# A change to a kernel

A Trainium2 kernel in raw Bass. Each change is traced through the code before it is run; then its result is given, and at the end why.

## The inputs

From the reference program:

~~~python
kernel_name = 'mk_gnn_preln_d4_gnn_r8_50d02f'
~~~

The reference program's inputs, by name, type and shape:

~~~text
x: float32 [12500, 32]
src: int32 [200000]
dst: int32 [200000]
edge_attr_3: float32 [200000, 3]
edge_weight: float32 [200000]
L1_gnn_stn1_w: float32 [125, 1, 64]
L1_gnn_stn1_b: float32 [64]
L1_gnn_stn2_w: float32 [125, 64, 64]
L1_gnn_stn2_b: float32 [64]
L1_gnn_stn3_w: float32 [64, 64]
L1_gnn_stn3_b: float32 [64]
L1_gnn_stn4_w: float32 [64, 3]
L1_gnn_stn4_b: float32 [3]
L1_gnn_conv_w: float32 [125, 32, 32]
L1_gnn_conv_b: float32 [32]
L3_gnn_W_gat: float32 [32, 128]
L3_gnn_attn_l: float32 [4, 32]
L3_gnn_attn_r: float32 [4, 32]
L3_gnn_W_ih: float32 [96, 128]
L3_gnn_W_hh: float32 [96, 32]
L3_gnn_b_ih: float32 [96]
L3_gnn_b_hh: float32 [96]
~~~

## The kernel

This version passes the check below. Parts that the changes do not touch are left out, as marked.

~~~python
from contextlib import ExitStack
import concourse.bass as bass
from concourse import mybir
F32 = mybir.dt.float32
I32 = mybir.dt.int32
BF16 = mybir.dt.bfloat16
ALU = mybir.AluOpType
ACT = mybir.ActivationFunctionType
AX = mybir.AxisListType.X
P = 128
N = 12500
E = 200000
D = 32
NB = -(-N // P)
NP = NB * P
L = 1568
SC = 16
SN = L // SC
NBIN = NB + 1
CH = 8
RING = 4
T = 1664
NC = T // CH
NI = NC // RING
ROWS = (NC + 1) * CH * P
WA, WB = 8, 4
PIECE = NC // 8
PT = PIECE * CH
FULL = E // L
# ... lines 30 to 35 stand in the diff
    def __init__(self, nc, name):
        self.nc, self.name, self.stack, self.sems = nc, name, ExitStack(), []
    def sb(self, name, shape, dt=F32):
        return self.stack.enter_context(self.nc.sbuf_tensor(f"{self.name}_{name}", shape, dt))
    def ps(self, name, shape, dt=F32):
        return self.stack.enter_context(self.nc.psum_tensor(f"{self.name}_{name}", shape, dt))
# ... lines 42 to 53 left out
def at(ap, k):
# ... lines 55 to 57 left out
    return ap[bass.ds(k, 1)].rearrange(f"a {' '.join(names)} -> (a {names[0]}) {' '.join(names[1:])}")
def part(tile, k, size):
    return tile[:, bass.ds(k * size, size)]
# ... lines 61 to 69 left out
def constants(nc, k):
    with Phase(nc, "cst") as ph:
        made = ph.sem("made")
        raw = ph.sb("raw", [P, T], I32)
        with nc.Block() as block:
            @block.gpsimd
            def _(pool):
                pool.iota(raw[:, :], pattern=[[1, T]], base=0, channel_multiplier=0).then_inc(made, 1)
                pool.iota(k["part_i"][:, :], pattern=[[0, 1]], base=0, channel_multiplier=1).then_inc(made, 1)
                pool.memset(k["ident"][:, :], 0.0).then_inc(made, 1)
# ... lines 80 to 92 left out
                dve.tensor_copy(k["ident_b"][:, :], k["ident"][:, :])
# ... lines 94 to 107 left out
def layernorm_relu(nc, name, xs, hs, table, width=D):
# ... lines 109 to 142 left out
def sort_edges(nc, name, k, key, fields, rec, W, beside=None):
    with Phase(nc, name) as ph:
        recs = ph.sb("recs", [P, L, W])
        blk = ph.sb("blk", [P, L])
        onehot = ph.sb("onehot", [P, 2, SC, NBIN], BF16)
# ... lines 148 to 154 left out
def count_edges(nc, name, k, key, fields, rec, W, recs, blk, onehot, base, step_blk, hist, rank, total):
    with Phase(nc, name) as ph:
# ... lines 157 to 200 left out
        with nc.Block() as block:
            @block.scalar
            def _(act):
                def body(i):
                    for q in range(2):
                        wait(act, hot[q], i)
                        act.activation(step_blk[:, q], part(blk, i * 2 + q, SC), ACT.Copy).then_inc(taken[q], 1)
# ... lines 208 to 220 left out
            def _(pe):
                def step(i, first, last):
                    for q in range(2):
                        pe.wait_ge(hot[q], i + 1)
                        for j in range(SC):
                            ins = pe.matmul(hist[0:NBIN, 0:1], onehot[:, q, j, :], k["ones_b"][:, 0:1],
                                            start=first and q == 0 and j == 0, stop=last and q == 1 and j == SC - 1,
                                            skip_group_check=True)
                        ins.then_inc(counted[q], 1)
# ... lines 230 to 237 left out
        with nc.Block() as block:
            @block.vector
            def _(dve):
# ... lines 241 to 271 left out
                dve.tensor_scalar(spread[0:NB, :], k["iota"][0:NB, :], small[0:NB, 2:3], None,
                                  ALU.is_ge).then_inc(ended_ready, 1)
# ... lines 274 to 276 left out
            def _(pe):
                pe.wait_ge(tiles_ready, 1)
                pe.matmul(rank[0][0:NBIN, 0:1], k["before"][0:NBIN, 0:NBIN], tiles, start=True,
                          stop=True).then_inc(start_found, 1)
# ... lines 281 to 289 left out
                ins.then_inc(keep_found, 1)
# ... lines 291 to 294 left out
                ins.then_inc(ended_found, 1)
def place_edges(nc, name, k, rec, W, recs, blk, onehot, base, step_blk, hist, rank, total, beside):
    with Phase(nc, name) as ph:
# ... lines 298 to 306 left out
        G = SC // 4
        step_taken, step_filled, step_hot, step_ranked, step_placed, scattered = (
            [ph.sem(f"{n}{q}") for q in range(2)] for n in ("st", "sf", "sh", "sr", "sp", "sc"))
        with nc.Block() as block:
            @block.scalar
            def _(act):
                def body(i):
                    done, gone = snap(act, i + 1), snap(act, i * (16 * SC))
                    for q in range(2):
                        wait(act, step_placed[q], i)
                        act.activation(step_blk[:, q], part(blk, i * 2 + q, SC), ACT.Copy).then_inc(step_taken[q], 1)
                        wait(act, scattered[q], gone)
                        act.activation(step_rec[:, q], part(recs, i * 2 + q, SC), ACT.Copy).then_inc(step_filled[q], 1)
# ... lines 320 to 364 left out
            def _(pe):
                def body(i):
                    done = snap(pe, i + 1)
                    for q in range(2):
# ... lines 369 to 389 left out
                        ins.then_inc(step_ranked[q], 1)
# ... lines 391 to 412 left out
class TablesBeside:
# ... lines 414 to 416 left out
        self.k, self.src, self.K, self.weights, self.tables = k, src, K, weights, tables
        self.plane, self.n = 25 * F, 125 * F // self.PIECE_COLS
    def reserve(self, ph, bank):
        n = self.n
        self.taken = ph.sb("taken", [P, 1, self.K])
        self.turned = ph.sb("turned", [P, P])
        self.product = ph.sb("product", [P, 5 * self.plane])
        self.bank, self.z_ps = bank, [ph.ps(f"z{b}", [P, 512]) for b in range(2)]
        self.copied, self.transposed, self.moved = (ph.sem(n) for n in ("copied", "transposed", "moved"))
        self.made, self.read = ([ph.sem(f"{name}{g}") for g in range(n)] for name in ("made", "read"))
        self.stored = [ph.sem(f"stored{a}") for a in range(5)]
    def take(self, act, pieces, before, after):
        for g in pieces:
# ... lines 430 to 434 left out
            act.activation(self.product[:, o:o + self.PIECE_COLS], self.z_ps[g % 2][:, 0:self.PIECE_COLS],
                           ACT.Copy).then_inc(self.read[g], 1)
    def scalar(self, act, i, q):
        before, after = snap(act, i * 2 + q), snap(act, i * 2 + (q + 1))
        wait(act, self.transposed, before)
        act.activation(self.taken[:, :, :], self.src[:, bass.ds(i * 2 + q, 1), 0:self.K], ACT.Copy).then_inc(self.copied, 1)
# ... lines 441 to 444 left out
        act.activation(self.turned[0:self.K, :], self.bank[0:self.K, 0:P], ACT.Copy).then_inc(self.moved, 1)
# ... lines 446 to 448 left out
    def turn(self, pe, i, q):
        pe.wait_ge(self.copied, snap(pe, i * 2 + (q + 1)))
        wait(pe, self.moved, snap(pe, i * 2 + q))
        pe.nop(nofuse=True)
        pe.transpose(self.bank[0:self.K, 0:P], self.taken[:, 0, :], self.k["ident"][:, :]).then_inc(self.transposed, 1)
    def multiply(self, pe, i, q):
        before, after = snap(pe, i * 2 + q), snap(pe, i * 2 + (q + 1))
# ... lines 456 to 474 left out
R2 = dict(lo=0, keep=8, idx=(16, 24), w=32, words=96)
R3 = dict(lo=0, keep=8, idx=(16,), w=24, words=88)
# ... lines 477 to 493 left out
    dve.tensor_tensor(s["w2"][:, :, :, 1], s["pos"][:, :, :], s["cell"][:, :, :], ALU.subtract)
    dve.drain()
    dve.tensor_scalar(s["w2"][:, :, :, 0], s["w2"][:, :, :, 1], -1.0, 1.0, ALU.mult, ALU.add)
    dve.drain()
    dve.tensor_tensor(s["bc"][:, :, :, :], s["w2"][:, :, 1, :].unsqueeze(3).to_broadcast([P, PT, 2, 2]),
                      s["w2"][:, :, 2, :].unsqueeze(2).to_broadcast([P, PT, 2, 2]), ALU.mult)
    dve.drain()
def prepare_by_source(nc, k, rec, r1, r2):
    with Phase(nc, "pa") as ph:
# ... lines 503 to 506 left out
        odd, even, w_a, t0, t1, t2 = (ph.sb(n, [P, PT]) for n in ("odd", "even", "w_a", "t0", "t1", "t2"))
        ends = ph.sb("ends", [P, PT, 2])
        corners = ph.sb("corners", [P, PT, 2, 4])
# ... lines 510 to 516 left out
        with nc.Block() as block:
# ... lines 518 to 526 left out
            def _(dve):
                def body(i):
                    for q in range(2):
# ... lines 530 to 539 left out
                        w2 = s["w2"][:, :, :, :].rearrange("p t a w -> p (t a) w")
# ... lines 541 to 548 left out
                        ia, ib, ic = (s["cell"][:, :, n] for n in range(3))
# ... lines 550 to 574 left out
                        for o, t, rows in zip(R2["idx"], (t0, t1), (75.0, 50.0)):
                            dve.scalar_tensor_tensor(two[:, q, :, o:o + CH].bitcast(I32), by_chunk(col), rows, by_chunk(t[:, :]),
                                                     ALU.mult, ALU.add)
                        dve.tensor_copy(one[:, q, :, R1["col"]:R1["col"] + CH].bitcast(I32), by_chunk(col))
                        for dst, rr in ((one[:, q], R1), (two[:, q], R2)):
                            dve.tensor_copy(dst[:, :, rr["lo"]:rr["lo"] + CH], by_chunk(lo))
                            dve.tensor_copy(dst[:, :, rr["keep"]:rr["keep"] + CH], by_chunk(part(k["keep"], n, PT)))
# ... lines 582 to 584 left out
            def _(act):
                def body(i):
                    for q in range(2):
                        n = i * 2 + q
                        act.wait_ge(computed[q], i + 1)
                        act.activation(one[:, q, :, R1["hats"]:], knots[:, :, :].rearrange("p (c t) n -> p c (t n)", t=CH * 3), ACT.Copy)
                        act.activation(two[:, q, :, R2["w"]:], corners[:, :, :, :].rearrange("p (c t) a w -> p c (t a w)", t=CH), ACT.Copy)
# ... lines 592 to 595 left out
                looped(act, NC // PIECE // 2, body)
                for q in range(2):
                    act.wait_ge(stored[q], 32 * (NC // PIECE // 2))
def prepare_moved(nc, k, r1, moved, r3):
    with Phase(nc, "pm") as ph:
# ... lines 601 to 608 stand in the diff
        with nc.Block() as block:
            @block.sync
            def _(sp):
                def body(i):
                    for q in range(2):
# ... lines 614 to 619 left out
            def _(dve):
                def body(i):
                    for q in range(2):
                        n = i * 2 + q
                        dve.wait_ge(loaded[q], snap(dve, (i + 1) * 32))
                        if q:
                            dve.wait_ge(packed[0], i + 1)
                        else:
# ... lines 628 to 644 stand in the diff
                looped(dve, NC // PIECE // 2, body)
            @block.scalar
            def _(act):
                def body(i):
                    for q in range(2):
                        n = i * 2 + q
                        act.wait_ge(computed[q], i + 1)
                        act.activation(out[:, q, :, R3["w"]:], corners[:, :, :, :].rearrange("p (c t) a w -> p c (t a w)", t=CH), ACT.Copy)
                        act.drain().then_inc(packed[q], 1)
                        act.wait_ge(packed[q], i + 1)
                        act.dma_start(piece_of(r3, n), out[:, q]).then_inc(stored[q], 16)
# ... lines 656 to 658 left out
def prepare_by_target(nc, k, rec, r4):
    with Phase(nc, "pb") as ph:
        r = ph.sb("r", [P, PT, WB])
        out = ph.sb("out", [P, PIECE, R4["words"]])
        loaded, packed, stored = (ph.sem(n) for n in ("loaded", "packed", "stored"))
        rec3 = rec.rearrange("(c p t) w -> c p (t w)", p=P, t=CH)
# ... lines 665 to 711 left out
def segment_pass(nc, name, k, rec, r, gathers, outs, products, prepare=None, weigh=None, scale=None):
    words, ng = r["words"], len(gathers)
    with Phase(nc, name) as ph:
        recs = ph.sb("recs", [P, RING, words])
        rows = [ph.sb(f"rows{n}", [P, RING, CH, run]) for n, (_, _, run) in enumerate(gathers)]
        onehot = ph.sb("onehot", [P, 2, CH, P])
# ... lines 718 to 723 left out
        with nc.Block() as block:
            @block.sync
            def _(sp):
                def load(c, q, m):
                    wait(sp, chained[q], c(1, m - 1))
                    sp.dma_start(recs[:, q, :], at(rec, chunk(c, q, m))).then_inc(loaded[q], 16)
# ... lines 730 to 780 left out
            def _(pe):
                def multiply(c, q, m):
# ... lines 783 to 786 left out
                    for j in range(CH):
                        for out, operands in enumerate(products([t[:, q, j] for t in rows], q % 2, j, extra)):
                            for a, rhs in enumerate(operands):
                                ins = pe.matmul(sums[out](q % 2, j), onehot[:, q % 2, j, :], rhs,
                                                start=a == 0, stop=a == len(operands) - 1)
                    ins.then_inc(summed[q], 1)
                stages(pe, [(0, multiply)])
            @block.scalar
            def _(act):
                def store(c, q, m):
                    act.wait_ge(chained[q], c(1, m))
                    for t, (w, dram) in zip(carried, outs):
                        act.dma_start(at(dram, chunk(c, q, m)), t[:, q % 2].rearrange("p j w -> p (j w)")).then_inc(stored[q], 16)
# ... lines 800 to 804 left out
def block_sums(nc, name, k, results):
    READ = 28
    LAST_ROW = (NC - 1) * CH * P + CH - 1
    with Phase(nc, name) as ph:
        got = [ph.sem(f"got{n}") for n in range(3)]
        by_row = [bass.AP(dram.tensor, dram.offset, [[w, LAST_ROW + 1], [CH * w, P], [1, w]]) for w, dram, _ in results]
        def read(eng, n):
            with eng.Fori(n * READ, (n + 1) * READ) as b:
                row = eng.value_load(k["last"][0:1, bass.ds(b, 1)], min_val=0, max_val=LAST_ROW)
                for rows, (_, _, tile) in zip(by_row, results):
                    eng.dma_start(tile[:, bass.ds(b, 1), :].rearrange("p b w -> p (b w)"), at(rows, row)).then_inc(got[n], 16)
            eng.wait_ge(got[n], 16 * READ * len(results))
        with nc.Block() as block:
# ... lines 818 to 824 left out
            def _(pool):
                for w, dram, tile in results:
                    rows = dram.rearrange("c p (j w) -> (c p j) w", w=w)
                    for b in range(2 * READ, NB):
                        pool.indirect_dma_start(out=tile[:, b, :], out_offset=None, in_=rows,
# ... lines 830 to 850 stand in the diff
    per = 512 // M
    with Phase(nc, name) as ph:
        taken = ph.sb("taken", [P, 2, G, K])
        turned = ph.sb("turned", [P, 2, G * P])
        t_ps = [[ph.ps(f"t{r}{n}", [P, 512]) for n in range(2)] for r in range(2)]
        o_ps = [[ph.ps(f"o{r}{n}", [P, 512]) for n in range(-(-G // per))] for r in range(2)]
        copied, transposed, moved, multiplied, out_copied = (
            [ph.sem(f"{n}{r}") for r in range(2)] for n in ("copied", "transposed", "moved", "multiplied", "out_copied"))
        with nc.Block() as block:
            @block.scalar
            def _(act):
                def take(r, i):
                    wait(act, transposed[r], i)
                    act.activation(taken[:, r], part(src, i * 2 + r, G)[:, :, 0:K], ACT.Copy).then_inc(copied[r], 1)
                def copy_out(r, i):
                    act.wait_ge(multiplied[r], snap(act, i + 1))
                    for n, o in enumerate(o_ps[r]):
                        g = min(per, G - n * per)
                        act.activation(dst[:, bass.ds((i * 2 + r) * G + n * per, g), :],
                                       o[:, 0:g * M].rearrange("p (g m) -> p g m", m=M), ACT.Copy)
# ... lines 871 to 890 left out
            def _(pe):
                def transpose(r, i):
                    pe.wait_ge(copied[r], snap(pe, i + 1))
                    wait(pe, moved[r], i)
                    pe.nop(nofuse=True)
                    for g in range(G):
                        ins = pe.transpose(t_ps[r][g // 4][0:K, (g % 4) * P:(g % 4 + 1) * P], taken[:, r, g, :], k["ident"][:, :])
                    ins.then_inc(transposed[r], 1)
                def multiply(r, i):
                    pe.wait_ge(moved[r], snap(pe, i + 1))
                    wait(pe, out_copied[r], i)
                    for g in range(G):
                        ins = pe.matmul(o_ps[r][g // per][:, (g % per) * M:(g % per + 1) * M],
                                        turned[0:K, r, g * P:(g + 1) * P], weights, start=True, stop=True)
                    ins.then_inc(multiplied[r], 1)
# ... lines 906 to 916 left out
def turn_blocks(nc, name, k, src, K, blocks, dst):
    with Phase(nc, name) as ph:
        taken = ph.sb("taken", [P, 2, 4, K])
        t_ps = [ph.ps(f"t{r}", [P, 512]) for r in range(2)]
        copied, transposed, moved = ([ph.sem(f"{n}{r}") for r in range(2)] for n in ("copied", "transposed", "moved"))
        with nc.Block() as block:
            @block.scalar
            def _(act):
                def body(i):
                    for r in range(2):
                        wait(act, transposed[r], i)
                        act.activation(taken[:, r], part(src, i * 2 + r, 4), ACT.Copy).then_inc(copied[r], 1)
                looped(act, blocks // 8, body)
            @block.vector
            def _(dve):
                def body(i):
                    done = snap(dve, i + 1)
                    for r in range(2):
                        dve.wait_ge(transposed[r], done)
                        dve.tensor_copy(dst[0:K, bass.ds((i * 2 + r) * (4 * P), 4 * P)], t_ps[r][0:K, :]).then_inc(moved[r], 1)
                looped(dve, blocks // 8, body)
            @block.tensor
            def _(pe):
                def body(i):
                    done = snap(pe, i + 1)
                    for r in range(2):
                        pe.wait_ge(copied[r], done)
                        wait(pe, moved[r], i)
                        pe.nop(nofuse=True)
                        for g in range(4):
                            ins = pe.transpose(t_ps[r][0:K, g * P:(g + 1) * P], taken[:, r, g, :], k["ident"][:, :])
                        ins.then_inc(transposed[r], 1)
                looped(pe, blocks // 8, body)
def elu(nc, name, h, scale=None, bias=None):
    M = h.shape[2]
# ... lines 952 to 977 left out
def load(nc, name, pairs):
    with Phase(nc, name) as ph:
        moved = ph.sem("moved")
        with nc.Block() as block:
            @block.sync
            def _(sp):
                with nc.allow_non_contiguous_dma(reason="small transposed weights"):
                    for dst, src in pairs:
                        sp.dma_start(dst, src).then_inc(moved, 16)
                sp.wait_ge(moved, 16 * len(pairs))
# ... lines 988 to 994 left out
def by_tile(nc, name, k, table, w, spread):
    with Phase(nc, name) as ph:
        rows = ph.sb("rows", [P, T // P, P * w], BF16)
        got, stored = ph.sem("got"), ph.sem("stored")
        blocks = table.rearrange("(b p) w -> b (p w)", p=P)
        with nc.Block() as block:
            @block.gpsimd
            def _(pool):
                for n in range(T // P):
                    pool.indirect_dma_start(out=rows[:, n, :], out_offset=None, in_=blocks,
                                            in_offset=bass.IndirectOffsetOnAxis(ap=k["tile_block"][:, n:n + 1], axis=0)
                                            ).then_inc(got, 16)
            @block.sync
            def _(sp):
                sp.wait_ge(got, 16 * (T // P))
                sp.dma_start(spread.rearrange("(n p) w -> p n w", p=P), rows[:, :, :]).then_inc(stored, 16)
                sp.wait_ge(stored, 16)
def turn_steps(ph, k, recs, lo, loaded, per_load, users_done, onehot, turned, t_ps, hot, transposed, copied):
    def make_hot(dve):
        def step(c, q, m):
# ... lines 1015 to 1017 left out
            for j in range(CH):
                dve.tensor_scalar(onehot[:, q % 2, j, :], k["iota"][:, 0:P], recs[:, q, lo + j:lo + j + 1], None, ALU.is_equal)
            dve.drain().then_inc(hot[q], 1)
        return step
    def transpose(pe):
        def step(c, q, m):
            free, n = two_before(q, m)
# ... lines 1025 to 1031 stand in the diff
        def step(c, q, m):
# ... lines 1033 to 1046 stand in the diff
        raw = ph.sb("raw", [P, RING, CH, WA])
        tabs = ph.sb("tabs", [P, RING, CH, 3 * W], BF16)
# ... lines 1049 to 1057 stand in the diff
        z = [ph.sb(f"z{r}", [P, weights.shape[1]]) for r in range(2)]
        picked, z_stored = ([ph.sem(f"{n}{r}") for r in range(2)] for n in ("picked", "z_stored"))
        z_made, z_read = ([[ph.sem(f"{n}{q}{g}") for g in range(GROUPS)] for q in range(RING)] for n in ("z_made", "z_read"))
        loaded, gathered, hot, transposed, copied, looked, finished, stored = (
            ph.ring(n) for n in ("ld", "ga", "ho", "tr", "co", "lo", "fi", "st"))
        make_hot, transpose, copy = turn_steps(ph, k, recs, R1["lo"], loaded, 48, finished, onehot, turned, t_ps,
                                               hot, transposed, copied)
        rec3 = rec.rearrange("(c p t) w -> c p (t w)", p=P, t=CH)
        spread4 = spread.rearrange("(c t) (n w) -> c n t w", t=CH, w=3 * W)
        with nc.Block() as block:
            @block.sync
            def _(sp):
                def step(c, q, m):
# ... lines 1071 to 1075 left out
                def store_z(c, q, m):
                    if q % 2:
                        sp.wait_ge(z_read[q][GROUPS - 1], c(1, m))
                        sp.dma_start(at(z_table, c.i * 2 + (q // 2 + 2 * (m - 1))), z[q // 2][:, :]).then_inc(z_stored[q // 2], 16)
                stages(sp, [(0, step), (2, store_z)])
# ... lines 1081 to 1083 left out
            def _(pool):
                def step(c, q, m):
# ... lines 1086 to 1096 left out
            def _(dve):
# ... lines 1098 to 1110 left out
                def pick(c, q, m):
                    if q % 2 == 0:
                        wait(dve, z_made[q + 1][GROUPS - 1], c(1, m - 1))
                        dve.tensor_copy(operand[0:K, q // 2, :],
                                        turned_src[0:K, bass.ds((c.i * 2 + q // 2) * P, P)]).then_inc(picked[q // 2], 1)
                stages(dve, [(0, pick), (0, make_hot(dve)), (1, finish)])
            @block.tensor
            def _(pe):
                def look_up(c, q, m):
                    free, n = two_before(q, m)
                    pe.wait_ge(copied[q], c(1, m))
                    pe.wait_ge(loaded[q], c(48, m))
                    wait(pe, finished[free], c(1, n))
                    for j in range(CH):
                        ins = pe.matmul(l_ps[q % 2][:, j * 3 * W:(j + 1) * 3 * W], turned[:, q % 2, j * P:(j + 1) * P], tabs[:, q, j, :],
                                        start=True, stop=True)
                    ins.then_inc(looked[q], 1)
                def multiply(c, q, m):
                    if q % 2 == 0:
                        pe.wait_ge(picked[q // 2], c(1, m))
                    for g in range(GROUPS):
                        if g >= 2:
                            pe.wait_ge(z_read[q][g - 2], c(1, m))
                        else:
                            wait(pe, z_read[(q + 3) % RING][GROUPS - 2 + g], c(1, m if q else m - 1))
                        o = ((q % 2) * GROUPS + g) * PIECE_Z
                        pe.matmul(z_ps[g % 2][:, 0:PIECE_Z], operand[0:K, q // 2, :], weights[:, o:o + PIECE_Z],
                                  start=True, stop=True).then_inc(z_made[q][g], 1)
                stages(pe, [(0, transpose(pe)), (1, look_up), (0, multiply)])
            @block.scalar
            def _(act):
                def store(c, q, m):
                    act.wait_ge(finished[q], c(1, m))
                    act.dma_start(at(moved, chunk(c, q, m)), out[:, q % 2].rearrange("p t w -> p (t w)")).then_inc(stored[q], 16)
                def take(c, q, m):
                    if q % 2 == 0:
                        wait(act, z_stored[q // 2], c(16, m - 1))
                    for g in range(GROUPS):
                        act.wait_ge(z_made[q][g], c(1, m))
                        o = ((q % 2) * GROUPS + g) * PIECE_Z
                        act.activation(z[q // 2][:, o:o + PIECE_Z], z_ps[g % 2][:, 0:PIECE_Z], ACT.Copy).then_inc(z_read[q][g], 1)
                stages(act, [(0, copy(act)), (1, store), (0, take)])
                for q in range(RING):
                    act.wait_ge(stored[q], 16 * NI)
def max_pass(nc, k, r4, table, kept_rows, maxima):
    W = D + 4
    HALF = CH // 2
    with Phase(nc, "mx") as ph:
        recs = ph.sb("recs", [P, RING, R4["words"]])
        rows = ph.sb("rows", [P, RING, CH, W])
# ... lines 1161 to 1164 left out
        banks = [ph.ps(f"s{n}", [P, 512]) for n in range(CH)]
# ... lines 1166 to 1169 left out
        with nc.Block() as block:
            @block.sync
            def _(sp):
                def step(c, q, m):
                    wait(sp, chained[q], c(1, m - 1))
                    sp.dma_start(recs[:, q, :], at(r4, chunk(c, q, m))).then_inc(loaded[q], 16)
                def keep_rows(c, q, m):
                    sp.wait_ge(gathered[q], c(16 * CH, m))
                    sp.dma_start(at(kept_rows, chunk(c, q, m)), rows[:, q].rearrange("p j w -> p (j w)")).then_inc(rows_stored[q], 16)
                stages(sp, [(0, step), (2, keep_rows)])
# ... lines 1180 to 1182 left out
            def _(pool):
                def step(c, q, m):
# ... lines 1185 to 1195 left out
            def _(dve):
# ... lines 1197 to 1206 left out
                def chain(c, q, m):
                    free, n = two_before(q, m)
                    dve.tensor_scalar(drop[:, :], recs[:, q, R4["keep"]:R4["keep"] + CH], -1.0, NEG, ALU.add, ALU.mult)
                    for h in range(2):
                        dve.wait_ge(scored[q][h], c(1, m))
                        for j in range(HALF * h, HALF * (h + 1)):
                            ins = dve.tensor_reduce(tile_max[:, j, :], banks[j][:, :].rearrange("p (h e) -> p h e", e=P), axis=AX, op=ALU.max)
                        ins.then_inc(reduced[q][h], 1)
# ... lines 1215 to 1224 left out
            def _(pe):
                def score(c, q, m):
# ... lines 1227 to 1229 left out
                    for h in range(2):
                        wait(pe, reduced[free][h], c(1, n))
                        for j in range(HALF * h, HALF * (h + 1)):
                            pe.matmul(banks[j][:, :], other[:, q % 2, j, :], k["ident_b"][:, :].unsqueeze(1).to_broadcast([P, 4, P]),
                                      start=True, stop=False, skip_group_check=True)
                            for head in range(4):
                                ins = pe.matmul(banks[j][:, head * P:(head + 1) * P],
                                                rows[:, q, j, D + head:D + head + 1].to_broadcast([P, P]), k["ident"][:, :],
                                                start=False, stop=head == 3, skip_group_check=True)
                        ins.then_inc(scored[q][h], 1)
# ... lines 1240 to 1248 left out
def attention_pass(nc, k, r4, kept_rows, spread, result):
    W, OUT = 8, 4 * D + 4
    with Phase(nc, "at") as ph:
        recs = ph.sb("recs", [P, RING, R4["words"]])
        rows = ph.sb("rows", [P, RING, CH, D + 4])
        tabs = ph.sb("tabs", [P, RING, CH, 3 * W], BF16)
        own = ph.sb("own", [P, CH, W])
        onehot = ph.sb("onehot", [P, RING, CH, P])
        turned = ph.sb("turned", [P, 2, CH * P], BF16)
# ... lines 1258 to 1260 left out
        t_ps = [ph.ps(f"t{b}", [P, 512]) for b in range(2)]
        s_ps = [[ph.ps(f"s{r}{b}", [P, 512]) for b in range(3)] for r in range(2)]
        l_ps = [s[2][:, 512 - CH * 3 * W:512] for s in s_ps]
        loaded, hot, transposed, copied, looked, scored, powered, built, summed, chained, stored = (
# ... lines 1265 to 1268 left out
        with nc.Block() as block:
            @block.sync
            def _(sp):
                def step(c, q, m):
# ... lines 1273 to 1275 left out
                    sp.dma_start(rows[:, q].rearrange("p j w -> p (j w)"), at(kept_rows, n)).then_inc(loaded[q], 16)
# ... lines 1277 to 1290 left out
            def _(dve):
# ... lines 1292 to 1305 left out
                def weigh(c, q, m):
# ... lines 1307 to 1325 left out
            def _(pe):
                def transpose(c, q, m):
                    before, n = one_before(q, m)
                    pe.wait_ge(hot[q], c(1, m))
                    wait(pe, copied[before], c(1, n))
                    for j in range(CH):
                        ins = pe.transpose(t_ps[j // 4][:, (j % 4) * P:(j % 4 + 1) * P], onehot[:, q, j, :], k["ident"][:, :])
                    ins.then_inc(transposed[q], 1)
                def look_up(c, q, m):
                    free, n = two_before(q, m)
                    pe.wait_ge(copied[q], c(1, m))
                    wait(pe, chained[free], c(1, n))
                    for j in range(CH):
                        ins = pe.matmul(l_ps[q % 2][:, j * 3 * W:(j + 1) * 3 * W], turned[:, q % 2, j * P:(j + 1) * P], tabs[:, q, j, :],
                                        start=True, stop=True)
                    ins.then_inc(looked[q], 1)
                def multiply(c, q, m):
# ... lines 1343 to 1345 left out
                    for j in range(CH):
                        ins = pe.matmul(s_ps[q % 2][j // 3][:, (j % 3) * OUT:(j % 3 + 1) * OUT], onehot[:, q, j, :],
                                        weighted[:, q % 2, j, :], start=True, stop=True)
                    ins.then_inc(summed[q], 1)
                stages(pe, [(2, multiply), (1, look_up), (0, transpose)])
            @block.scalar
            def _(act):
                def copy(c, q, m):
# ... lines 1354 to 1356 left out
                    for b in range(2):
                        act.activation(turned[:, q % 2, b * 4 * P:(b + 1) * 4 * P], t_ps[b][:, :], ACT.Copy)
                    act.drain().then_inc(copied[q], 1)
# ... lines 1360 to 1370 left out
def spline_gnn(nc, x, src, dst, edge_attr, edge_weight, stn1_w, stn1_b, stn2_w, stn2_b, stn3_w, stn3_b, stn4_w, stn4_b,
               conv_w, conv_b, w_gat, attn_l, attn_r, w_ih, w_hh, b_ih, b_hh, out):
    def dram(name, shape, dt=F32):
        return nc.dram_tensor(name, shape, dt, kind="Internal").ap()
    rec_src, rec_dst = dram("rec_src", [ROWS, WA]), dram("rec_dst", [ROWS, WB])
    r1, r2, r3, r4 = (dram(f"r{n}", [NC, P, r["words"]]) for n, r in enumerate((R1, R2, R3, R4), 1))
    h_table = dram("h_table", [NP, D])
# ... lines 1378 to 1384 stand in the diff
    q_table, kept_rows = dram("q_table", [NP, D + 4]), dram("kept_rows", [NC, P, CH * (D + 4)])
    maxima = dram("maxima", [NC, P, CH * 4])
    m_parts, m_spread = dram("m_parts", [NP, 24], BF16), dram("m_spread", [T, P * 24], BF16)
    sums_att = dram("sums_att", [NC, P, CH * 132])
    with ExitStack() as whole:
        def sb(name, shape, dt=F32):
            return whole.enter_context(nc.sbuf_tensor(name, shape, dt))
        k = {"iota": sb("iota", [P, T]), "part": sb("part", [P, 1]), "part_i": sb("part_i", [P, 1], I32),
             "ident": sb("ident", [P, P]), "before": sb("before", [P, P]), "ident_b": sb("ident_b", [P, P], BF16),
             "before_b": sb("before_b", [P, P], BF16), "ones": sb("ones", [P, P]), "ones_b": sb("ones_b", [P, P], BF16),
             "keep": sb("keep", [P, T]), "last": sb("last", [P, NB], I32), "tile_block": sb("tile_block", [P, T // P], I32)}
        xs, hs_padded = sb("xs", [P, NB, D]), sb("hs", [P, NZ, D])
        hs = hs_padded[:, 0:NB, :]
        degree = sb("degree", [P, NB])
        def add_to_x(name, sums, scale=None, bias=None):
            def work(dve):
                if scale is not None:
                    dve.tensor_tensor(sums[:, :, :], sums[:, :, :], scale.unsqueeze(2).to_broadcast([P, NB, D]), ALU.mult)
                    dve.drain()
                if bias is not None:
                    dve.tensor_tensor(sums[:, :, :], sums[:, :, :], bias.unsqueeze(1).to_broadcast([P, NB, D]), ALU.add)
# ... lines 1406 to 1415 left out
        def knot_products(ph):
            bc = ph.sb("bc", [P, CH, 5, 5])
# ... lines 1418 to 1430 left out
        segment_pass(nc, "p1", k, r1, R1, [(h_table, R1["col"], D)], [(D, sums_d), (126, sums_knots)],
                     lambda rows, r, j, extra: [[rows[0]], [extra["knots"][:, r, j, :]]], prepare=knot_products)
        with Phase(nc, "tables") as ph:
            h1 = ph.sb("h1", [P, NB, 64])
            with Phase(nc, "first") as ph1:
                knots, sums = ph1.sb("knots", [P, NB, 126]), ph1.sb("sums", [P, NB, D])
                w1, b1 = ph1.sb("w1", [125, 64]), ph1.sb("b1", [P, 64])
                load(nc, "lw1", [(w1[:, :], stn1_w), (b1[:, :], stn1_b.partition_broadcast(P))])
# ... lines 1439 to 1445 left out
                transform(nc, "t1", k, knots, 125, w1[:, :], 64, h1)
                elu(nc, "e1", h1, degree[:, :], b1[:, :])
            layernorm_relu(nc, "ln1", xs, hs, None)
            w2 = ph.sb("w2", [64, 125 * 64])
            load(nc, "lw2", [(w2[:, :].rearrange("i (n o) -> i n o", o=64), stn2_w.rearrange("n i o -> i n o"))])
            sort_edges(nc, "sb", by_dst, dst, [(src, 1, I32), (edge_weight, 1, F32)], rec_dst, WB,
                       TablesBeside(k, h1, 64, w2, 64, [
                           ((0, 2, 4), z_even.rearrange("(b p a m) f -> b p a (m f)", p=P, a=3, m=25)),
# ... lines 1454 to 1460 stand in the diff
            w3, w4 = ph.sb("w3", [64, 64]), ph.sb("w4", [64, 4])
            on_vector(nc, "w40", lambda dve: dve.memset(w4[:, :], 0.0))
            load(nc, "lw3", [(b2[:, :], stn2_b.partition_broadcast(P)), (b3[:, :], stn3_b.partition_broadcast(P)),
                             (b4[:, :], stn4_b.partition_broadcast(P)), (w3[:, :], stn3_w), (w4[:, 0:3], stn4_w)])
            with Phase(nc, "pairs") as ph1:
                pairs = ph1.sb("pairs", [P, NB, 128])
                block_sums(nc, "bs2", k, [(128, sums_pairs, pairs)])
                on_vector(nc, "pair", lambda dve: dve.tensor_tensor(h2[:, :, :], pairs[:, :, 0:64], pairs[:, :, 64:], ALU.add))
# ... lines 1469 to 1472 left out
            on_vector(nc, "t4b", lambda dve: dve.tensor_tensor(t[:, :, 0:3], t[:, :, 0:3],
                                                               b4[:, :].unsqueeze(1).to_broadcast([P, NB, 3]), ALU.add))
            rest, parts = ph.sb("rest", [P, NB, 4]), ph.sb("parts", [P, NB, 3, 4], BF16)
            on_vector(nc, "tp", lambda dve: split_parts(dve, t[:, :, :], rest[:, :, :], parts))
            load(nc, "st4", [(t_table.rearrange("(b p) w -> p b w", p=P), t[:, :, :]),
# ... lines 1478 to 1491 stand in the diff
            block_sums(nc, "bs3", k, [(4 * D, sums_pairs, quads)])
            def fold_quads(dve):
                dve.tensor_tensor(quads[:, :, 0:2 * D], quads[:, :, 0:2 * D], quads[:, :, 2 * D:], ALU.add)
                dve.drain()
                dve.tensor_tensor(sums[:, :, :], quads[:, :, 0:D], quads[:, :, D:2 * D], ALU.add)
# ... lines 1497 to 1499 left out
        segment_pass(nc, "p2", by_dst, r4, R4, [(h_table, R4["col"], D)], [(D, sums_d)],
                     lambda rows, r, j, extra: [[rows[0]]], scale=R4["w"])
# ... lines 1502 to 1506 left out
        with Phase(nc, "heads") as ph:
# ... lines 1508 to 1510 left out
            load(nc, "lg", [(gat[:, :], w_gat), (attn[:, 0, :], attn_l.partition_broadcast(D)),
# ... lines 1512 to 1563 left out
def fold_heads(nc, gat_t, ih_t, from_heads):
    with Phase(nc, "fh") as ph:
        ps, done = ph.ps("ps", [P, 512]), ph.sem("done")
        with nc.Block() as block:
            @block.tensor
            def _(pe):
                pe.matmul(ps[:, 0:3 * D], gat_t[:, :], ih_t[:, :], start=True, stop=True).then_inc(done, 1)
# ... lines 1571 to 1624 left out
~~~

## The check

Each version is built for the chip and then run in the instruction-level simulator with its race detector on. The run must end, and the outputs must be finite and agree with the reference within bounds. A version can fail by a data race, a semaphore race, a deadlock, NaN or inf, wrong values, a read of memory that it has not written, or a refusal by the build. The simulator fills memory that was never written with NaN and refuses most reads of bytes that still belong to an earlier tile.

## Change 1, to the kernel above

~~~diff
--- before.py
+++ after.py
@@ -30,6 +30,7 @@
 REST = E - FULL * L
 LASTN = N - (NB - 1) * P
 NEG = float(2.0 ** 100)
+KW = 2 * 25 * 3
 NZ = 2 * NI
 assert P * L >= E and L % SC == 0 and T >= NB + E / P and NC % RING == 0 and NC % 8 == 0 and NZ >= NB and NZ % 8 == 0 and SN == NB and NB % 14 == 0
 class Phase:
@@ -601,8 +602,8 @@
         old = ph.sb("old", [P, 2, PIECE, 24])
         u = ph.sb("u", [P, 2, PIECE, CH * 3])
         s = cells(ph)
-        t0 = ph.sb("t0", [P, PT])
-        corners = ph.sb("corners", [P, PT, 2, 4])
+        t0, t1 = ph.sb("t0", [P, PT]), ph.sb("t1", [P, PT])
+        corners = ph.sb("corners", [P, PT, 4, 2])
         out = ph.sb("out", [P, 2, PIECE, R3["words"]])
         loaded, computed, packed, stored = (
             [ph.sem(f"{n}{q}") for q in range(2)] for n in ("loaded", "computed", "packed", "stored"))
@@ -628,17 +629,20 @@
                             wait(dve, packed[1], i)
                         wait(dve, stored[q], snap(dve, i * 16))
                         spline_cells(dve, u[:, q, :, :].rearrange("p c (t a) -> p (c t) a", a=3), s)
-                        dve.tensor_tensor(corners[:, :, :, :], s["w2"][:, :, 0, :].unsqueeze(3).to_broadcast([P, PT, 2, 4]),
-                                          s["bc"][:, :, :, :].rearrange("p t b c -> p t (b c)").unsqueeze(2).to_broadcast([P, PT, 2, 4]),
+                        dve.tensor_tensor(corners[:, :, :, :], s["w2"][:, :, 0, :].unsqueeze(2).to_broadcast([P, PT, 4, 2]),
+                                          s["bc"][:, :, :, :].rearrange("p t b c -> p t (b c)").unsqueeze(3).to_broadcast([P, PT, 4, 2]),
                                           ALU.mult)
                         ia, ib, ic = (s["cell"][:, :, n] for n in range(3))
                         dve.scalar_tensor_tensor(t0[:, :], ib, 5.0, ic, ALU.mult, ALU.add)
-                        dve.drain()
-                        dve.scalar_tensor_tensor(t0[:, :], ia, 25.0, t0[:, :], ALU.mult, ALU.add)
+                        dve.tensor_scalar(t1[:, :], ia, 2.0, 73.0, ALU.is_ge, ALU.mult)
+                        dve.drain()
+                        dve.scalar_tensor_tensor(t0[:, :], t0[:, :], 3.0, ia, ALU.mult, ALU.add)
+                        dve.drain()
+                        dve.tensor_tensor(t0[:, :], t0[:, :], t1[:, :], ALU.add)
                         dve.drain()
                         o = R3["idx"][0]
                         dve.scalar_tensor_tensor(out[:, q, :, o:o + CH].bitcast(I32), old[:, q, :, R1["col"]:R1["col"] + CH].bitcast(I32),
-                                                 125.0, t0[:, :].rearrange("p (c t) -> p c t", t=CH), ALU.mult, ALU.add)
+                                                 float(KW), t0[:, :].rearrange("p (c t) -> p c t", t=CH), ALU.mult, ALU.add)
                         dve.tensor_copy(out[:, q, :, 0:CH], old[:, q, :, 0:CH])
                         dve.tensor_copy(out[:, q, :, R3["keep"]:R3["keep"] + CH], old[:, q, :, R1["keep"]:R1["keep"] + CH])
                         dve.drain().then_inc(computed[q], 1)
@@ -830,21 +834,21 @@
                                                 in_offset=bass.IndirectOffsetOnAxis(ap=k["last"][:, b:b + 1], axis=0)
                                                 ).then_inc(got[2], 16)
                 pool.wait_ge(got[2], 16 * (NB - 2 * READ) * len(results))
-def corners_of(rows, groups, run):
-    return [bass.AP(t.tensor, t.offset + o * run, [t.ap[0], [5 * run, 2], [1, 2 * run]])
+def corners_of(rows, groups, run, step):
+    return [bass.AP(t.tensor, t.offset + o * run, [t.ap[0], [step * run, 2], [1, 2 * run]])
             for t, first in zip(rows, groups) for o in first]
-def corner_products(groups, run, width):
+def corner_products(groups, run, step, width):
     def of(rows, r, j, extra):
-        corners = corners_of(rows, groups, run)
-        return [corners if width == 4 * run else [v[:, b, :] for v in corners for b in range(2)]]
+        corners = corners_of(rows, groups, run, step)
+        return [corners if width == 4 * run else [v[:, pair, :] for v in corners for pair in range(2)]]
     return of
-def weigh_corners(r, groups, run):
+def weigh_corners(r, groups, run, step):
     def of(dve, rec, rows):
-        w = rec[:, r["w"]:r["w"] + 8 * CH].rearrange("p (t a b c) -> p t a b c", t=CH, a=2, b=2)
+        w = rec[:, r["w"]:r["w"] + 8 * CH].rearrange("p (t g b c) -> p t g b c", t=CH, g=2, b=2)
         for j in range(CH):
-            for a, v in enumerate(corners_of([t[:, j] for t in rows], groups, run)):
+            for g, v in enumerate(corners_of([t[:, j] for t in rows], groups, run, step)):
                 v = v.rearrange("p b (c f) -> p b c f", c=2)
-                dve.tensor_tensor(v, v, w[:, j, a].unsqueeze(3).to_broadcast([P, 2, 2, run]), ALU.mult)
+                dve.tensor_tensor(v, v, w[:, j, g].unsqueeze(3).to_broadcast([P, 2, 2, run]), ALU.mult)
     return of
 def transform(nc, name, k, src, K, weights, M, dst):
     G = 7
@@ -1025,7 +1029,7 @@
             pe.wait_ge(hot[q], c(1, m))
             wait(pe, copied[free], c(1, n))
             for j in range(CH):
-                ins = pe.transpose(t_ps[q % 2][j // 4][:, (j % 4) * P:(j % 4 + 1) * P], onehot[:, q % 2, j, :], k["ident"][:, :])
+                ins = pe.transpose(t_ps[q % 2][:, j * P:(j + 1) * P], onehot[:, q % 2, j, :], k["ident_b"][:, :])
             ins.then_inc(transposed[q], 1)
         return step
     def copy(act):
@@ -1033,14 +1037,12 @@
             free, n = two_before(q, m)
             act.wait_ge(transposed[q], c(1, m))
             wait(act, users_done[free], c(1, n))
-            for b in range(2):
-                act.activation(turned[:, q % 2, b * 4 * P:(b + 1) * 4 * P], t_ps[q % 2][b][:, :], ACT.Copy)
-            act.drain().then_inc(copied[q], 1)
+            act.activation(turned[:, q % 2, :], t_ps[q % 2][:, :], ACT.Copy).then_inc(copied[q], 1)
         return step
     return make_hot, transpose, copy
 def move_pass(nc, k, rec, r1, table, spread, moved, turned_src, K, weights, z_table):
     W = 4
-    GROUPS = 4
+    GROUPS = 5
     PIECE_Z = weights.shape[1] // (2 * GROUPS)
     with Phase(nc, "mv") as ph:
         recs = ph.sb("recs", [P, RING, 24])
@@ -1049,9 +1051,9 @@
         own = ph.sb("own", [P, CH, W])
         rows = ph.sb("rows", [P, 2, CH, W])
         out = ph.sb("out", [P, 2, CH, 3])
-        onehot = ph.sb("onehot", [P, 2, CH, P])
+        onehot = ph.sb("onehot", [P, 2, CH, P], BF16)
         turned = ph.sb("turned", [P, 2, CH * P], BF16)
-        t_ps = [[ph.ps(f"t{r}{b}", [P, 512]) for b in range(2)] for r in range(2)]
+        t_ps = [ph.ps(f"t{r}", [P, CH * P], BF16) for r in range(2)]
         l_ps = [ph.ps(f"l{r}", [P, 512]) for r in range(2)]
         z_ps = [ph.ps(f"z_ps{r}", [P, 512]) for r in range(2)]
         operand = ph.sb("operand", [P, 2, P])
@@ -1378,7 +1380,7 @@
     sums_d, sums_knots = dram("sums_d", [NC, P, CH * D]), dram("sums_knots", [NC, P, CH * 126])
     sums_pairs = dram("sums_pairs", [NC, P, CH * 128])
     z_even, z_odd = dram("z_even", [NP * 75, 64]), dram("z_odd", [NP * 50, 64])
-    z_conv = dram("z_conv", [NZ * P * 125, D])
+    z_conv = dram("z_conv", [NZ * P * KW, D])
     t_table = dram("t_table", [NP, 4])
     t_parts, t_spread = dram("t_parts", [NP, 12], BF16), dram("t_spread", [T, P * 12], BF16)
     moved = dram("moved", [NC, P, CH * 3])
@@ -1454,7 +1456,7 @@
                            ((1, 3), z_odd.rearrange("(b p a m) f -> b p a (m f)", p=P, a=2, m=25))]))
         prepare_by_target(nc, by_dst, rec_dst, r4)
         segment_pass(nc, "c2", k, r2, R2, [(z_even, R2["idx"][0], 7 * 64), (z_odd, R2["idx"][1], 7 * 64)], [(128, sums_pairs)],
-                     corner_products(((0,), (0,)), 64, 128), weigh=weigh_corners(R2, ((0,), (0,)), 64))
+                     corner_products(((0,), (0,)), 64, 5, 128), weigh=weigh_corners(R2, ((0,), (0,)), 64, 5))
         with Phase(nc, "dense") as ph:
             h2, h3, t = ph.sb("h2", [P, NB, 64]), ph.sb("h3", [P, NB, 64]), ph.sb("t", [P, NB, 4])
             b2, b3, b4 = ph.sb("b2", [P, 64]), ph.sb("b3", [P, 64]), ph.sb("b4", [P, 3])
@@ -1478,14 +1480,16 @@
                              (t_parts.rearrange("(b p) w -> p b w", p=P), parts[:, :, :, :].rearrange("p b s w -> p b (s w)"))])
             by_tile(nc, "bt", k, t_parts, 12, t_spread)
         with Phase(nc, "moving") as ph:
-            w5, turned = ph.sb("w5", [D, 125 * D]), ph.sb("turned", [D, NZ * P])
-            load(nc, "lw5", [(w5[:, :].rearrange("i (n o) -> i n o", o=D), conv_w.rearrange("n i o -> i n o"))])
+            w5, turned = ph.sb("w5", [D, KW * D]), ph.sb("turned", [D, NZ * P])
+            w5_planes = w5[:, :].rearrange("i (h n a o) -> i h n a o", h=2, a=3, o=D)
+            load(nc, "lw5", [(w5_planes[:, h, :, a, :], conv_w[(2 * h + a) * 25:(2 * h + a + 1) * 25].rearrange("n i o -> i n o"))
+                             for h in range(2) for a in range(3)])
             turn_blocks(nc, "tb", k, hs_padded, D, NZ, turned)
             move_pass(nc, k, rec_src, r1, t_table, t_spread, moved, turned, D, w5,
-                      z_conv.rearrange("(b p m) f -> b p (m f)", p=P, m=125))
+                      z_conv.rearrange("(b p m) f -> b p (m f)", p=P, m=KW))
         prepare_moved(nc, k, r1, moved, r3)
-        segment_pass(nc, "c3", k, r3, R3, [(z_conv, R3["idx"][0], 32 * D)], [(4 * D, sums_pairs)],
-                     corner_products(((0, 25),), D, 4 * D), weigh=weigh_corners(R3, ((0, 25),), D))
+        segment_pass(nc, "c3", k, r3, R3, [(z_conv, R3["idx"][0], 20 * D)], [(4 * D, sums_pairs)],
+                     corner_products(((0, 15),), D, 3, 4 * D), weigh=weigh_corners(R3, ((0, 15),), D, 3))
         with Phase(nc, "third") as ph:
             quads, sums, b5 = ph.sb("quads", [P, NB, 4 * D]), ph.sb("sums", [P, NB, D]), ph.sb("b5", [P, D])
             load(nc, "lb5", [(b5[:, :], conv_b.partition_broadcast(P))])
~~~

### Trace

1. The hunks in order.
 - KW = 2*25*3 = 150 is added.
 - prepare_moved: a new t1, corners becomes [P, PT, 4, 2], and a new index formula goes into R3's idx.
 - corners_of, corner_products and weigh_corners take a `step`.
 - turn_steps: the transpose writes one tile per parity in bf16, using ident_b. The copy is one activation carrying its own increment.
 - move_pass: GROUPS goes from 4 to 5. onehot is BF16, and t_ps is two BF16 tiles instead of four fp32 ones.
 - z_conv has 150 rows per node. c2 passes step 5.
 - w5 is loaded as six plane groups. c3 gathers 20*D with groups (0, 15) and step 3.

2. Does the new index name the right row? w5 is laid out as (h n a o), so a row is 75h + 3n + a, holding plane 2h + a of the first coordinate, with n = 5*ib + ic.
 - t0 = 3n + ia, plus 73 when ia >= 2.
 - ia = 1 gives 3n+1 (h=0, a=1), and the next row is a=2, plane 2.
 - ia = 2 gives 3n+75 (h=1, a=0), then plane 3. ia = 3 gives 3n+76, then plane 4.
 - Each is correct. The load takes `conv_w[(2 * h + a) * 25:...]` for h in 0..1 and a in 0..2, which ends at 125, so all 150 planes of w5 are written.
 - The largest index is below 104*128*150 = 1,996,800, under 2^24, so the fp32 arithmetic is exact.

3. Do the weights pair with the corners?
 - Corner (b, c) sits 3*(5b + c) = 15b + 3c rows on. Groups (0, 15) give b, step 3 gives c, and the run of 2*D gives the pair in a.
 - The weight tile is (bc, a), read as `(t g b c)` with g = b, b = c and c = a. They match.
 - The last row touched is 15+3+1 = 19, inside the gather of 20.
 - R2 keeps step 5 and its old weight order. c3's product is two operands of 2x64 = 128 columns, and fold_quads adds all four D groups. This closes.

4. Are t0 and t1 safe on VectorE, where the Trainium skill's Vector page warns that a same-engine read after write is not safe by itself?
 - t0 (first form) and t1 are written, then `dve.drain()`. t0 is updated, then drained. t1 is added, then drained. The index is read after that.
 - The body ends with `dve.drain().then_inc(computed[q], 1)`, which covers rewriting in the next trip.
 - t1 is 832 bytes. Closed.

5. Are the bf16 transposes legal?
 - Input onehot, identity ident_b and output t_ps are all BF16. [P, 1024] in bf16 is 2048 bytes, exactly one bank.
 - Each of the eight blocks is 128 elements, even, unit step, and starts 256 bytes after the one before. This is the pairing under which the Trainium skill's PSUM page says each element lands at its own address.
 - `turned` is [P, 2, 1024] BF16, so one activation covers all 1024 columns. 0 and 1 are exact.
 - The increment sits on the only activation, so the removed drain leaves nothing uncovered.
 - PSUM in move_pass becomes t 2 + l 2 + z 2 = 6 banks.

6. Does GROUPS = 5 fit in size? weights.shape[1] = 4800 and PIECE_Z = 4800 // 10 = 480, which fits in one bank of 512 fp32. Groups of odd q run from offset 2400 to 4800, so z is filled exactly. z grows by 6400 bytes, w5 by 3200, and onehot shrinks by 4096. The two largest printed tiles live here are turned at 53,248 bytes and z at 38,400; the sum is far from 208 KiB as far as printed lines show.

7. Does the bank rotation of z_ps still agree with its waits? The matmul writes `z_ps[g % 2]`.
 - For g >= 2 it waits `z_read[q][g - 2]`, same parity: group 2 waits for 0, 3 for 1, 4 for 2. Good.
 - For g < 2 it waits `z_read[(q + 3) % RING][GROUPS - 2 + g]`.
 - With GROUPS = 4, g = 0 waited for group 2 of the previous step (bank 0) and g = 1 for group 3 (bank 1).
 - With GROUPS = 5, g = 0 waits for group 3, which lived in bank 1. Bank 0 was last used by group 4 of the previous step, whose read g = 0 does not wait for. g = 1 waits for group 4, a read of bank 0, while it writes bank 1.

8. First trips by hand. Step q=0, m=1: PE writes groups 0, 1, 2, 3, 4 to banks 0, 1, 0, 1, 0. ACT reads in that order and increments `z_read[0][g]` per group. Step q=1, m=1, g=0: PE waits `z_read[0][3]` >= 1, then writes bank 0. ACT's activation for group 4 reads bank 0 after z_read[0][3] was raised. Its completion raises only `z_read[0][4]`, which PE waits on at g = 1, after the write. The same occurs from q=3 to q=0 of the next trip, through `m if q else m-1`, and at every later step.

9. Could another wait order the two? The candidates between multiply(s) and multiply(s+1) on PE are transpose(s+1) and look_up(s).
 - look_up(s) waits `copied[q]` of s. On ACT the stages are copy(s), store(s-1), take(s), so copied for s precedes take(s) and says nothing about its group 4.
 - copied for s+1 follows take(s) on ACT, but PE meets it in look_up(s+1), after multiply(s+1).
 - transpose(s+1) waits hot of s+1 and copied of two steps before.
 - look_up's `finished[free]` is two steps before s.
 - `picked`, used only for even q, comes from DVE, which waits `z_made[q + 1][GROUPS - 1]`: a PE increment, not ACT's read.
 - For odd q there is no such wait at all.
 - SP's wait on `z_read[q][GROUPS - 1]` runs two stages late and covers older steps. Some lines of finish and make_hot are left out, but a printed chain from ACT's group-4 read of step s back to PE before multiply(s+1) does not exist.

10. Is this a fault in effect? PE writes z_ps[0] while ACT may still read z_ps[0]: the same bank, same partitions, same bytes. The Trainium skill's PSUM page makes a TensorE write beside a ScalarE read in one bank and quadrant a collision that the hardware does not arbitrate. Eight transposes and eight matmuls on PE often separate them in time, but nothing orders them, and a race detector judges ordering.

11. Weighing. Index, weights, plane loads, bf16 transposes and sizes close. The odd GROUPS breaks the bank parity of the cross-step wait, unordered from the second step of move_pass on every pass. No build refusal is visible earlier. The forecast is a data race on z_ps[0] between the PE matmul of group 0 and the ACT read of group 4 of the step before.

Verdict before the run: it fails with a data race (chance of passing: 5 in 100).

### Result

The version failed with a data race.

~~~text
PsumBankConflict: PSUM bank conflict (core 0): Activation READ(mv_z_ps0) and the earlier PE WRITE(mv_z_ps0) both use PSUM bank 4, partitions 0-31, and nothing orders them: the earlier instruction is PE instruction #20644 and engine Activation is only synchronized with PE instructions through #20627.
Prior Instruction I-7548 :  PE Matmult wait:S[mv_z_read03]>=1 out=[dt.float32@mv_z_ps0_set:[[512, 128], [1, 480]]] in=[dt.float32@moving_w5_set+2400:[[4800, 32], [1, 480]], dt.float32@mv_operand_set:[[256, 32], [1, 128]]] start_tensor_calc=True stop_tensor_calc=True tile_size=(32, 128) tile_position=(0, 0)  update:S[mv_z_made10]++1
Current Instruction I-7782 : ACT Activation wait:S[mv_z_made04]>=1 out=[dt.float32@mv_z0_set+1920:[[4800, 128], [1, 480]]] in=[dt.float32@mv_z_ps0_set:[[512, 128], [1, 480]], 0, 1, 0] func=ActivationFunctionType.Copy  update:S[mv_z_read04]++1
~~~

## Trying a fix

Step 7 found it. PE #20644, waiting `mv_z_read03`, writes `mv_z_ps0`; the current ACT read, offset 1920 = 4 * 480, is group 4, and ACT knows PE only through #20627. Each early group needs the previous step's last read of its own bank: 4, then 3.

~~~diff
--- before.py
+++ after.py
@@ -1135,5 +1135,5 @@
                             pe.wait_ge(z_read[q][g - 2], c(1, m))
                         else:
-                            wait(pe, z_read[(q + 3) % RING][GROUPS - 2 + g], c(1, m if q else m - 1))
+                            wait(pe, z_read[(q + 3) % RING][GROUPS - 1 - g], c(1, m if q else m - 1))
                         o = ((q % 2) * GROUPS + g) * PIECE_Z
                         pe.matmul(z_ps[g % 2][:, 0:PIECE_Z], operand[0:K, q // 2, :], weights[:, o:o + PIECE_Z],
~~~

With `GROUPS = 5`, group 0 waits for read 4 and group 1 for read 3, so both banks are free before their matmuls. No deadlock arises: ACT reads group 4 after a matmul that PE has already issued. Counts and space do not change, and the next increment of each waited semaphore still follows its wait. The remaining risk is a fault in the bf16 transposes or the new c3 layout that this race hid; the arithmetic of both closes. Chance of passing: 88 in 100.

The patched version passed the check.

The run confirms that waiting for reads 4 and 3, in that order, closes the reported race, and that the bf16 transposes and the new c3 layout hold in the simulator; the patched version was not run on a chip. The patch cures the fault and keeps the whole change. Group 0's matmul no longer overlaps the previous step's group 4 read, which one bank cannot allow. No other printed place needs the repair.

## Why change 1 failed

The code's wait arithmetic decides. A cross-step wait must cover the last read of the bank about to be written: it names that read or something ordered after it. `GROUPS - 2 + g` names that read only while `GROUPS` is even, and the evenness of 4 protected these lines. By the Trainium skill's PSUM page, a TensorE write and a ScalarE read meeting in one bank and quadrant collide without arbitration. A chip can be harmed: group 4's values may be overwritten before they are copied (not run).

The trace in hindsight. Step 7 decided it, and step 8 gave the reported pair. Recounted: 4800 // 10 = 480; 104*128*150 = 1,996,800; z grows 2*800*4 = 6400 bytes; 6 PSUM banks, with z_ps0 fifth, agreeing with bank 4 in the message.

Step 9 admits left-out lines of `finish` and `make_hot`. The message settles that doubt for the reported pair: it says that nothing orders the two, and it names the PE write as the earlier one, which a chain from the read to that write would have held back. The remark in step 10 that transposes and matmuls "often separate them in time" was a guess. Steps 2 to 6 are not contradicted: the patched version keeps those parts and passed.

To carry over. When a group count over alternating PSUM banks changes from even to odd, recompute for each cross-step wait which bank the awaited read used and compare it with the bank about to be written, at the step boundary and at the ring's wrap. Where the banks differ, ask whether the awaited read is ordered after the last read of the bank about to be written. Group 1's old wait for read 4 was enough, since ACT reads group 3 before group 4; group 0's wait for read 3 was not.
